# A change to a kernel

A Trainium2 kernel in raw Bass. Each change is traced through the code before it is run; then its result is given, and at the end why.

## The inputs

The reference program's inputs, by name, type and shape:

~~~text
x: float32 [4, 48, 48, 128]
L0_conv_in_proj_w: float32 [512, 128]
L0_conv_conv_w: float32 [256, 1, 3, 3]
L0_conv_conv_b: float32 [256]
L0_conv_x_proj_w: float32 [4, 40, 256]
L0_conv_dt_proj_w: float32 [4, 256, 8]
L0_conv_dt_proj_b: float32 [4, 256]
L0_conv_A_logs: float32 [1024, 16]
L0_conv_Ds: float32 [1024]
L0_conv_norm_g: float32 [256]
L0_conv_norm_b: float32 [256]
L0_conv_out_proj_w: float32 [128, 256]
L0_ffn_sigma: float32 [16]
L0_ffn_phi: float32 [4096, 16]
L0_ffn_M_u: float32 [4, 3, 128, 128]
L0_ffn_M_phi_plus: float32 [4, 16, 128, 128]
L0_ffn_M_phi_minus: float32 [4, 16, 128, 128]
L0_ffn_log_weights: float32 [4]
L0_ffn_gumbel: float32 [4]
L1_conv_fw0: float32 [128, 128, 32, 2]
L1_conv_fw1: float32 [128, 128, 32, 2]
L1_conv_w1: float32 [128, 512]
L1_conv_b1: float32 [512]
L1_conv_w2: float32 [512, 128]
L1_conv_b2: float32 [128]
L1_ffn_gate_w: float32 [64, 128]
L1_ffn_gate_b: float32 [64]
L1_ffn_weight1: float32 [64, 129, 512]
L1_ffn_weight2: float32 [64, 513, 128]
L2_conv_w_qkv: float32 [128, 384]
L2_conv_w_out: float32 [128, 128]
L2_conv_b_out: float32 [128]
L2_ffn_gate_w: float32 [64, 128]
L2_ffn_gate_b: float32 [64]
L2_ffn_weight1: float32 [64, 129, 512]
L2_ffn_weight2: float32 [64, 513, 128]
L3_conv_alpha_in: float32 [1]
L3_conv_beta_in: float32 [1]
L3_conv_W_la: float32 [128, 128]
L3_conv_b_la: float32 [128]
L3_conv_W_ga: float32 [128, 128]
L3_conv_b_ga: float32 [128]
L3_conv_W_lb: float32 [128, 128]
L3_conv_b_lb: float32 [128]
L3_conv_W_gb: float32 [128, 128]
L3_conv_b_gb: float32 [128]
L3_conv_alpha_o: float32 [1]
L3_conv_beta_o: float32 [1]
L3_conv_W_go: float32 [128, 128]
L3_conv_b_go: float32 [128]
L3_conv_W_lo: float32 [128, 128]
L3_conv_b_lo: float32 [128]
L3_ffn_router_w: float32 [128, 8]
L3_ffn_router_b: float32 [8]
L3_ffn_expert_w: float32 [8, 128, 128]
L3_ffn_expert_b: float32 [8, 128]
~~~

## The kernel

This version passes the check below. Parts that the changes do not touch are left out, as marked.

~~~python
from contextlib import ExitStack
import numpy as np
import concourse.bass as bass
from concourse import mybir
P = 128
B, H, W, C = 4, 48, 48, 128
S = H * W
T = B * S
G = T // 256
GB = G // B
HALF = S // 2
F32 = mybir.dt.float32
# ... lines 13 to 30 left out
class Signals:
    def __init__(self, nc, stage, names):
        self.nc = nc
        self.named = {n: nc.alloc_semaphore(f"{stage}_{n}") for n in names.split()}
        self.all = list(self.named.values())
    def __getitem__(self, name):
        return self.named[name]
    def clear(self):
        for s in self.all:
            self.nc.gpsimd.sem_clear(s)
        self.nc.all_engine_barrier()
    def release(self):
        for s in self.all:
            self.nc.release_semaphore(s)
    def end(self):
        self.clear()
        self.release()
def bc(ap, shape):
    return ap.to_broadcast(shape)
def layer_norm(nc, name, X, XN, eps):
    NT = 2 * G
    BY_DVE, STEP = 36, 12
    with ExitStack() as ctx:
        st = ctx.enter_context(nc.sbuf_tensor(name + "_stats", [P, NT, 6], F32))
        mean = ctx.enter_context(nc.sbuf_tensor(name + "_mean", [P, NT], F32))
        var = ctx.enter_context(nc.sbuf_tensor(name + "_var", [P, NT], F32))
# ... lines 57 to 102 left out
def norm_and_turn(nc, name, X, XN, eps, ident=None, out_of=None, stores=()):
# ... lines 104 to 106 left out
    with ExitStack() as ctx:
        def sb(n, shape):
            return ctx.enter_context(nc.sbuf_tensor(f"{name}_{n}", shape, F32))
        st = sb("stats", [P, NT, 6])
        mean, var, std, rstd, shift = (sb(n, [P, NT]) for n in "mean var std rstd shift".split())
        epst = sb("eps", [P, 1])
        ps = ctx.enter_context(nc.psum_tensor(name + "_ps", [P, 8, 512], F32)) if out_of is not None else None
# ... lines 114 to 124 left out
        with nc.Block() as block:
# ... lines 126 to 131 left out
                        sp.wait_ge(s["held"], -(-tiles // 4))
# ... lines 133 to 136 left out
            def _(dve):
# ... lines 138 to 152 left out
                def scale(part):
# ... lines 154 to 171 left out
            def _(act):
                def scale(part):
# ... lines 174 to 208 left out
        ps = ctx.enter_context(nc.psum_tensor(name + "_ps", [P, 2, 512], F32))
# ... lines 210 to 249 left out
def bias_rows(nc, ctx, name, biases):
    widths = [int(np.prod(b.shape)) for b in biases]
    total = sum(widths)
    rows = ctx.enter_context(nc.sbuf_tensor(name + "_bias", [P, total], F32R))
    ones = ctx.enter_context(nc.sbuf_tensor(name + "_ones", [P, P], F32R))
    with nc.sbuf_tensor(name + "_raw", [33, 2, total], F32) as raw, nc.sbuf_tensor(name + "_plain", [P, total], F32) as plain:
# ... lines 256 to 258 left out
        with nc.Block() as block:
            @block.vector
            def _(dve):
                dve.memset(plain[:, :], 0.0).then_inc(s["cleared"], 1)
                dve.wait_ge(s["cleared"], 1)
                dve.tensor_copy(rows[:, :], plain[:, :]).then_inc(s["cleared"], 1)
# ... lines 265 to 270 left out
            def _(act):
                act.wait_ge(s["cleared"], 2)
                act.activation(rows[0:1, :], raw[0:1, 0, :], ACT.Copy).then_inc(s["high"], 1)
                act.activation(raw[32:33, 1, :].bitcast(F32R), raw[32:33, 0, :], ACT.Copy).then_inc(s["high"], 1)
        s.end()
    return ones, [rows[:, a:a + n] for a, n in zip(at, widths)]
R_ORDER = 384
NCH = S // R_ORDER
D2 = 2
NST = 16
# ... lines 281 to 287 stand in the diff
def window(ap, section):
    k, n = section
    if k % 2 == 0:
        return ap[:, n * WIN:(n + 1) * WIN].rearrange("p (a b) -> p a b", b=48)
    return ap.rearrange("p (h w) -> p w h", w=W)[:, n * 16:(n + 1) * 16, :]
def window_cuts(d):
    bank_edge = 512 if d == 0 else 256
    edges = sorted({0, WIN, bank_edge, bank_edge // 48 * 48, -(-bank_edge // 48) * 48})
    return list(zip(edges, edges[1:]))
def selective_scan_mixer(nc, xt_dram, x_in, x_out, w, rows):
    with ExitStack() as ctx:
        def sb(name, shape, dt=F32):
            return ctx.enter_context(nc.sbuf_tensor("ss_" + name, shape, dt))
        win = sb("win", [P, 512])
        convw = sb("convw", [P, D2, 9])
        convb = sb("convb", [P, D2])
        xpw = sb("xpw", [P, D2, 160])
        wtap = sb("wtap", [P, 9, P])
        XTpad = sb("xtpad", [P, 50, 50])
        dtw = sb("dtw", [96, 4, 256])
        a_neg = sb("a_neg", [P, 4, D2, NST])
        ds = sb("ds", [P, 4, D2])
        dsum = sb("dsum", [P, D2])
        ng = sb("ng", [P, D2])
        nb = sb("nb", [P, D2])
        wout = sb("wout", [P, D2, P])
        ident = sb("ident", [P, P])
        zero = sb("zero", [P, P], BF16)
        over = sb("over", [P, P])
        eps = sb("eps", [P, 1])
        xb = sb("xb", [P, 18, C])
        xc = sb("xc", [P, D2, S])
        y = sb("y", [P, D2, S])
        XT = sb("xt", [P, S])
        sz = sb("sz", [P, D2, S])
        dtr = sb("dtr", [96, S])
        dt = sb("dt", [P, 2, D2, WIN])
        dtu = sb("dtu", [P, 2, D2, WIN])
# ... lines 326 to 331 stand in the diff
            n = int(np.prod(shape))
            names = "abcd"[:len(shape)]
            kw = {c: s for c, s in zip(names, shape)}
            return work[:, at:at + n].rearrange(f"p ({' '.join(names)}) -> p {' '.join(names)}", **kw)
        size = DEEP * D2 * WIN
        drive, hid, weighed = (part(n * size, [DEEP, D2, WIN]) for n in range(3))
        xpad, rowsb = part(0, [D2, 50, 50]), part(2 * size, [S])
        sq, sd = part(0, [D2, S]), part(2 * S, [S])
        load_all(nc, "ss_weights", [
            (win[:, :], w["win"]), (convw[:, :, :], w["convw"]), (convb[:, :], w["convb"]),
            (wtap[:, :, :].rearrange("p t d -> p (t d)"), spread(w["convrow"], 9 * P)),
            (xpw[:, :, :], w["xpw"]), (dtw[:, :, :], w["dtw"]),
# ... lines 344 to 350 stand in the diff
        with nc.Block() as block:
            @block.sync
            def _(sp):
                sp.dma_start(XT[:, :], xt_dram[:, 0:S]).then_inc(s1["loaded"], 16)
            @block.scalar
            def _(act):
                act.activation(a_neg[:, :, :, :], a_neg[:, :, :, :], ACT.Exp).then_inc(exp_ready, 1)
            @block.vector
            def _(dve):
                ch = Chain(dve, own)
                dve.memset(zero[:, :], 0.0)
                dve.memset(over[:, :], 1.0 / 256)
                dve.memset(eps[:, :], 1e-5)
                dve.memset(dtr[32:64, :], 1.0)
                dve.memset(XTpad[:, :, :], 0.0)
                dve.tensor_tensor(wtap[:, :, :], wtap[:, :, :], bc(win[:, None, P:2 * P], [P, 9, P]), ALU.mult)
                ch.link(dve.tensor_tensor(dsum[:, :], ds[:, 0, :], ds[:, 1, :], ALU.add))
                for k in (2, 3):
                    ch.link(dve.tensor_tensor(dsum[:, :], dsum[:, :], ds[:, k, :], ALU.add))
# ... lines 370 to 376 stand in the diff
            scan_windows(nc, s2, s1, b, held)
            s2.clear()
            norm_gate_project(nc, s3, b, held)
            s3.clear()
        s1.clear()
        for s in (s1, s2, s3):
            s.release()
def project_and_convolve(nc, s, scan, b, v):
    ps, xc, y, win, wtap, XT, XTpad, xpad, rowsb, convw, convb, xpw, dsum, dtr, sz = (v[n] for n in "ps xc y win wtap XT XTpad xpad rowsb convw convb xpw dsum dtr sz".split())
    dtw, dt, dtu, ringb, ringc, rows = (v[n] for n in "dtw dt dtu ringb ringc rows".split())
# ... lines 387 to 395 left out
    with nc.Block() as block:
        @block.sync
        def _(sp):
            for c in range(NCH):
                sp.wait_ge(s["even_kept"], c + 1)
                sp.dma_start(rows[0:64, at(c)], rowsb[0:64, at(c)]).then_inc(scan["first_stored" if c < AHEAD else "even_stored"], 16)
                if c == AHEAD:
                    sp.wait_ge(scan["first_stored"], 16 * AHEAD)
                    for t in range(2):
                        sp.dma_start(ringb[:, t, :], bass.AP(rows.tensor, t * S, [[0, P], [1, WIN]])).then_inc(scan[f"b{t}"], 16)
                    sp.dma_start(ringc[:, 0, :], bass.AP(rows.tensor, 32 * S, [[0, P], [1, WIN]])).then_inc(scan["c0"], 16)
            sp.wait_ge(s["odd_kept"], NCH)
# ... lines 408 to 414 stand in the diff
            pool.wait_ge(s["loaded"], 16)
            pool.tensor_copy(XTpad[:, 1:49, 1:49], XT[:, :].rearrange("p (h w) -> p h w", w=W)).then_inc(s["framed"], 1)
        @block.tensor
        def _(pe):
            pe.wait_ge(s["loaded"], 16)
            for c in range(NCH):
                pe.matmul(ps[:, c, 0:R], win[:, 0:P], XT[:, at(c)], start=True, stop=True).then_inc(s["projected"], 1)
            for n, c in enumerate(LATE):
                pe.wait_ge(s["padded"], n + 1)
                pe.matmul(ps[:, n, 0:R], win[:, P:2 * P], XT[:, at(c)], start=True, stop=True).then_inc(s["projected"], 1)
            def gate(n):
                c, d = n // D2, n % D2
                if n >= 6:
                    pe.wait_ge(s["zgated"], n - 5)
                pe.matmul(ps[:, n % 6, 0:R], win[:, (2 + d) * P:(3 + d) * P], XT[:, at(c)], start=True, stop=True).then_inc(s["zed"], 1)
            def step_input(m):
                if m >= 2:
# ... lines 432 to 437 stand in the diff
                    pe.wait_ge(s["gated"], c - 1)
                for t in range(9):
                    i, j = t // 3, t % 3
                    ins = pe.matmul(ps[:, 6 + c % 2, 0:R], wtap[:, t, :], XTpad[:, 8 * c + i:8 * c + i + 8, j:j + W], start=t == 0, stop=t == 8)
                ins.then_inc(s["convolved"], 1)
                if c == 0:
                    pe.wait_ge(s["padded"], NCH + len(LATE))
                for n in range(4 * c, 4 * c + 4):
                    gate(n)
            for c in range(NCH):
# ... lines 448 to 453 left out
                for lo, hi, bank in ((0, 128, 2 * (c % 3)), (128, 160, 2 * (c % 3) + 1)):
                    for d in range(D2):
                        ins = pe.matmul(ps[0:hi - lo, bank, 0:R], xpw[:, d, lo:hi], xc[:, d, at(c)], start=d == 0, stop=d == 1)
# ... lines 457 to 512 left out
        def _(dve):
# ... lines 514 to 527 left out
            for d in range(D2):
                dve.wait_ge(s["gated"], ON_PE + NCH if d == 0 else D2 * NCH)
                dve.tensor_scalar(y[:, d, :], xc[:, d, :], dsum[:, d:d + 1], None, ALU.mult)
            across = rowsb[64:128, :].rearrange("p (w h) -> p h w", h=H)
            ranks = dtr[64:96, :].rearrange("p (w h) -> p h w", h=H)
            for c in range(NCH):
                dve.wait_ge(s["made"], c + 1)
                dve.tensor_copy(across[:, 8 * c:8 * c + 8, :], ps[64:128, 2 * (c % 3), 0:R].rearrange("p (h w) -> p h w", w=W)).then_inc(s["odd_kept"], 1)
                dve.wait_ge(s["even_kept"], c + 1)
                dve.tensor_copy(ranks[:, 8 * c:8 * c + 8, :], dtr[0:32, at(c)].rearrange("p (h w) -> p h w", w=W))
                if c >= NCH - D2 - 1 and c < NCH - 1:
                    d = c - (NCH - D2 - 1)
                    dve.wait_ge(scan["soft"], d + 1)
                    dve.scalar_tensor_tensor(dt[:, 0, d, :], dt[:, 0, d, :], 0.0, dtu[:, 0, d, :], ALU.max, ALU.add).then_inc(scan["added"], 1)
                    dve.wait_ge(scan["added"], d + 1)
                    dve.tensor_tensor(dtu[:, 0, d, :], dt[:, 0, d, :], xc[:, d, 0:WIN], ALU.mult).then_inc(scan["dt_ready"], 1)
def scan_windows(nc, s, pre, b, v):
# ... lines 545 to 556 stand in the diff
    PARTS = WIN // SIDE
    INPUT_AT, SUM_AT = (4, 5, 6, 7, 8, 9), (10, 11, 12, 13, 14)
    JOBS = len(INPUT_AT) + len(SUM_AT)
    EXP_AT, LOG_AT, READY_AT, SUM_LAST_AT = (6, 9), (7, 10), (11, 13), 12
    FIRST_Y, KEEP_AT = 5, (1, 2)
    def kept_jobs(i, n):
# ... lines 563 to 568 stand in the diff
            for stage, states in enumerate((INPUT_AT, SUM_AT)):
                if n in states:
                    m = states.index(n)
                    return i + 1, stage, m // PARTS, m % PARTS * SIDE, kept_jobs(i + 1, len(INPUT_AT) * stage + m + 1)
        return None
    def pieces(ap, section, d):
        source = window(ap, section)
        for a, e in window_cuts(d):
            if a % 48 == 0 and e % 48 == 0:
                yield d * WIN + a, d * WIN + e, source[:, a // 48:e // 48, :]
            else:
                yield d * WIN + a, d * WIN + e, source[:, a // 48, a % 48:a % 48 + e - a]
    with nc.Block() as block:
        @block.sync
        def _(sp):
            def load(ring, t, half, sem):
                k, n = SECTIONS[t // NST]
                row = 64 * (k % 2) + 32 * half + NST * (k // 2) + t % NST
                sp.dma_start(ring[:, t % RING, :], bass.AP(rows.tensor, row * S + n * WIN, [[0, P], [1, WIN]])).then_inc(s[f"{sem}{t % RING}"], 16)
# ... lines 588 to 599 left out
            for t in range(STATES):
# ... lines 601 to 605 left out
                if t == RING:
                    for n in range(S // P):
                        sp.dma_start(xb[:, n, :], x_in[bass.ds(b * S + n * P, P), :]).then_inc(s["kept_x"], 16)
                if t == 2 * RING:
                    sp.dma_start(XT[:, :], xt_dram[:, bass.ds(b * S + S, S)]).then_inc(pre["loaded"], 16)
            sp.wait_ge(s["kept_x"], 16 * S // P)
            sp.wait_ge(pre["loaded"], 16)
        @block.tensor
        def _(pe):
            def step_input(i, d, at):
                k, n = SECTIONS[i]
                weights = dtw[:, k, d * P:(d + 1) * P]
                return pe.matmul(side, weights, dtr[:, n * WIN + at:n * WIN + at + SIDE], start=True, stop=True)
            def step_sum(i, d, at):
                pe.wait_ge(s["soft"], D2 * i + d + 1)
                pe.matmul(side, ident[:, :], dt[:, i % 2, d, at:at + SIDE], start=True, stop=False, skip_group_check=True)
                return pe.matmul(side, ident[:, :], dtu[:, i % 2, d, at:at + SIDE], start=False, stop=True, skip_group_check=True)
            def beside(t):
                if job(t):
                    i, stage, d, at, _ = job(t)
                    pe.wait_ge(s["decayed"], 2 * t + 1)
                    (step_input, step_sum)[stage](i, d, at).then_inc(s["z_full"], 1)
# ... lines 628 to 635 stand in the diff
                    for a, e, rhs in list(pieces(y[:, d, :], SECTIONS[i], d))[part]:
                        pe.matmul(acc[:, a:e], ident[:, :], rhs, start=False, stop=False, skip_group_check=True)
                pe.wait_ge(s["weighted"], t + 1)
                pe.wait_ge(s["pool_weighted"], t + 1)
                if n == 0:
                    if i:
                        pe.wait_ge(s["kept"], D2 * (i - 1) + 1)
                    add_weighed(t, 0, 0, 512)
                    if i:
                        pe.wait_ge(s["kept"], D2 * i)
                    pe.matmul(ps[:, 1, :], zero[:, :], bc(zero[:, None, :], [P, 4, P]), start=True, stop=False, skip_group_check=True)
                else:
                    add_weighed(t, 0, 0, 512)
                add_weighed(t, 0, 512, WIN)
                add_weighed(t, 1, 0, 256).then_inc(s["summed"], 1)
                add_weighed(t, 1, 256, WIN).then_inc(s["summed"], 1)
        @block.scalar
        def _(act):
            def keep_step(t):
                i, stage, d, at, count = job(t)
                act.wait_ge(s["z_full"], count)
                if stage:
                    act.activation(dt[:, i % 2, d, at:at + SIDE], side, ACT.Copy).then_inc(s["z_kept"], 1)
                else:
                    act.activation(dt[:, i % 2, d, at:at + SIDE], side, ACT.Relu)
                    act.activation(dtu[:, i % 2, d, at:at + SIDE], side, ACT.Abs).then_inc(s["z_kept"], 1)
            def exp_step(i, d):
                act.wait_ge(s["z_kept"], kept_jobs(i, PARTS * (d + 1)))
                act.activation(dtu[:, i % 2, d, :], dtu[:, i % 2, d, :], ACT.Exp, scale=-1.0).then_inc(s["exponent"], 1)
            def log_step(i, d):
                act.wait_ge(s["exponent"], D2 * i + d + 1)
                act.activation(dtu[:, i % 2, d, :], dtu[:, i % 2, d, :], ACT.Ln, bias=1.0).then_inc(s["soft"], 1)
            def decays(t, d):
                i, n = t // NST, t % NST
                if n == 0 and i == 0:
                    act.wait_ge(s["added"], d + 1)
                elif n == 0:
                    act.wait_ge(s["z_kept"], kept_sums(i, d))
                    if d:
                        act.wait_ge(s["sum_last"], i)
                if t:
                    act.wait_ge(s["scanned"], 2 * t + d - 1)
                act.activation(decay[d], dt[:, i % 2, d, :], ACT.Exp, scale=a_neg[:, SECTIONS[i][0], d, n:n + 1]).then_inc(s["decayed"], 1)
            def copy_c(t):
# ... lines 680 to 688 stand in the diff
                act.activation(last[:, :, t % NST], hid[:, t % DEEP, :, end], ACT.Copy).then_inc(s["ended"], 1)
            def keep_sums(i, d):
                act.wait_ge(s["summed"], 2 * NST * (i + 1) - 1 + d)
# ... lines 692 to 697 stand in the diff
                if job(t):
                    keep_step(t)
                if t:
                    copy_c(t - 1)
                decays(t, 1)
                if t:
# ... lines 704 to 709 stand in the diff
                    if n in LOG_AT:
                        log_step(i + 1, LOG_AT.index(n))
            copy_c(LAST)
            for d in range(D2):
                keep_sums(len(SECTIONS) - 1, d)
# ... lines 715 to 727 stand in the diff
            for t in range(STATES):
                i, n = t // NST, t % NST
                step = -1 if SECTIONS[i][0] >= 2 else 1
# ... lines 731 to 736 stand in the diff
                        dve.wait_ge(s["weighted"], t - DEEP + 1)
                        dve.wait_ge(s["pool_weighted"], t - DEEP + 1)
                        dve.wait_ge(s["ended"], t - DEEP + 1)
                    start = 0.0 if i % NWIN == 0 else last[:, d, n:n + 1]
                    dve.tensor_tensor_scan(hid[:, t % DEEP, d, ::step], decay[d][:, ::step], drive[:, t % DEEP, d, ::step], start, ALU.mult, ALU.add).then_inc(s["scanned"], 1)
                    if d == 0 and t:
                        weigh(t - 1)
            weigh(LAST)
        @block.gpsimd
        def _(pool):
            def drive_state(t):
                if t > LAST:
                    return
                if t % NST == 0:
                    pool.wait_ge(s["dt_ready"], D2 * (t // NST + 1))
                pool.wait_ge(s[f"b{t % RING}"], 16 * (t // RING + 1))
# ... lines 753 to 765 stand in the diff
            def weigh_input(i, d):
                pool.wait_ge(s["z_kept"], kept_sums(i, d))
                if d:
                    pool.wait_ge(s["sum_last"], i)
                out = dtu[:, i % 2, d, :].rearrange("p (a b) -> p a b", b=48)
                pool.tensor_tensor(out, dt[:, i % 2, d, :].rearrange("p (a b) -> p a b", b=48), window(xc[:, d, :], SECTIONS[i]), ALU.mult).then_inc(s["dt_ready"], 1)
            drive_state(0)
            drive_state(1)
            for t in range(STATES):
                i, n = t // NST, t % NST
                drive_state(t + 2)
                weigh(t)
                if i + 1 < len(SECTIONS):
                    if n == SUM_LAST_AT:
                        pool.wait_ge(s["soft"], D2 * (i + 1) + 2)
                        z = dt[:, (i + 1) % 2, 1, WIN - SIDE:WIN]
                        pool.tensor_tensor(z, z, dtu[:, (i + 1) % 2, 1, WIN - SIDE:WIN], ALU.add).then_inc(s["sum_last"], 1)
                    if n in READY_AT:
                        weigh_input(i + 1, READY_AT.index(n))
def norm_gate_project(nc, s, b, v):
    ps, y, xb, over, eps, ng, nb, wout, x_out = (v[n] for n in "ps y xb over eps ng nb wout x_out".split())
    sq, sd, sz = v["sq"], v["sd"], v["sz"]
# ... lines 788 to 791 left out
    with nc.Block() as block:
# ... lines 793 to 840 left out
        def _(dve):
# ... lines 842 to 845 left out
            def scale(c):
# ... lines 847 to 855 left out
                dve.tensor_tensor(out, out, ps[:, 6 + c % 2, 0:R].rearrange("p (n c) -> p n c", c=C), ALU.add).then_inc(s["added"], 1)
# ... lines 857 to 875 left out
NEDGE = 4
# ... lines 877 to 882 left out
SEG_TRIOS = tuple(n // TRIO for n in SEG_SLOTS)
# ... lines 884 to 891 left out
PART_ROWS = (2 * SEG_SLOTS[0], 2 * (SLOTS_F - SEG_SLOTS[0]))
# ... lines 893 to 897 left out
def spectral_unit(nc, x_dram, out_dram, w, scratch):
# ... lines 899 to 901 left out
    with ExitStack() as held:
        def part(name, shape, dt=F32):
            return held.enter_context(nc.sbuf_tensor("fq_" + name, shape, dt))
# ... lines 905 to 910 left out
        ps = held.enter_context(nc.psum_tensor("fq_ps", [P, 8, 512], F32))
# ... lines 912 to 920 left out
def taps_to_bins(nc, w, x_dram, ps, U, turned, fe, fa, sign, far, far_r, mats, lags, wgt, root, taps_dram):
    GROUPS_K, RING_T = NK // 4, 8
    flat = U[:, :, :, :].rearrange("p g t c -> p (g t) c")
# ... lines 924 to 930 left out
    with ExitStack() as ctx:
        def sb(name, shape):
            return ctx.enter_context(nc.sbuf_tensor("bw_" + name, shape, F32))
# ... lines 934 to 1043 left out
                    dve.tensor_scalar(total_m, raw, wgt[0:raw.shape[0], 0:1], None, ALU.mult).then_inc(s["summed"], 1)
# ... lines 1045 to 1049 left out
def to_bins(nc, w, ps, U, turned, fe, fa, mats, lags, wgt, bins_dram, mats_dram):
    CG = C // 8
    RING_B = 4
    PHASES = 4
    flat = U[:, :, :, :].rearrange("p g t c -> p (g t) c")
# ... lines 1055 to 1071 left out
    with ExitStack() as ctx:
# ... lines 1073 to 1089 left out
        with nc.Block() as block:
            @block.tensor
            def _(pe):
# ... lines 1093 to 1118 left out
                for ph in range(PHASES):
                    for cg in range(CG):
                        turn(ph, cg)
                    last = turned_at(ph, CG - 1, 1)
# ... lines 1123 to 1152 left out
                    dve.scalar_tensor_tensor(total, raw, wgt[0:raw.shape[0], ph + 1:ph + 2], total, ALU.mult, ALU.add).then_inc(s["summed"], 1)
# ... lines 1154 to 1205 left out
def mix_bins(nc, w, bins_dram, taps_dram, mats_dram, prod_dram, back_dram):
# ... lines 1207 to 1210 left out
    LAST = {sum(SEG_TRIOS[:n + 1]) - 1: n for n in range(NEDGE - 1)}
# ... lines 1212 to 1219 left out
    with ExitStack() as ctx:
        def sb(name, shape, dt=F32):
            return ctx.enter_context(nc.sbuf_tensor("mb_" + name, shape, dt))
# ... lines 1223 to 1227 left out
        ps = ctx.enter_context(nc.psum_tensor("mb_ps", [P, 8, 512], F32))
# ... lines 1229 to 1423 left out
def from_bins(nc, w, back_dram, x_dram, out_dram):
# ... lines 1425 to 1427 left out
    with ExitStack() as ctx:
        def sb(name, shape):
            return ctx.enter_context(nc.sbuf_tensor("fb_" + name, shape, F32))
        ff, X = sb("ff", [PART_ROWS[0], 2, 32]), sb("x", [P, HALF_R, B, C])
        Z = sb("z", [PART_ROWS[0], RING_Z, 2, 2, STEP, B * C])
        ps = ctx.enter_context(nc.psum_tensor("fb_ps", [P, 8, 512], F32))
# ... lines 1434 to 1438 left out
        with nc.Block() as block:
# ... lines 1440 to 1479 left out
            def _(dve):
                for i in range(HALF_R):
                    dve.wait_ge(s["made"], i + 1)
                    row = X[:, i, :, :].rearrange("p b c -> p (b c)")
                    dve.tensor_tensor(row, row, ps[:, i % 8, :], ALU.add).then_inc(s["added"], 1)
# ... lines 1485 to 1489 left out
def fourier_mixer(nc, X, xn_dram, w):
    with ExitStack() as ctx:
        def sb(name, shape, dt=F32):
            return ctx.enter_context(nc.sbuf_tensor("ff_" + name, shape, dt))
        with nc.sbuf_tensor("ff_xn", [P, G, 2, C], F32) as XN:
# ... lines 1495 to 1498 left out
        with ExitStack() as inner:
            def part(name, shape):
                return inner.enter_context(nc.sbuf_tensor("ff_" + name, shape, F32))
# ... lines 1502 to 1516 left out
def transform_rows(nc, name, axis, xn_dram, dft, rows, spectrum, fw, weights, fetched):
    with ExitStack() as ctx:
        ps = ctx.enter_context(nc.psum_tensor(name + "_ps", [P, 8, 512], F32))
        s = Signals(nc, name, "loaded0 loaded1 loaded2 loaded3 made kept")
        loaded = s.all[:4]
        flat = spectrum[:, :, :, :].rearrange("c m f r -> c (m f) r")
# ... lines 1523 to 1567 left out
        ps = ctx.enter_context(nc.psum_tensor(name + "_ps", [P, 8, 512], F32))
# ... lines 1569 to 1586 left out
                    dve.tensor_copy(out, ps[:, f % 8, 0:2 * NR].rearrange("c (m r) -> c m r", m=2)).then_inc(s["kept"], 1)
# ... lines 1588 to 1591 left out
        ps = ctx.enter_context(nc.psum_tensor(name + "_ps", [P, 8, 512], F32))
# ... lines 1593 to 1629 left out
                        dve.tensor_copy(HT[:, b * S + n * 384:b * S + (n + 1) * 384], ps[:, 4 + g % 4, 0:384]).then_inc(s["added"], 1)
                    else:
                        out = HT[:, b * S:(b + 1) * S].rearrange("c (h u q) -> c q u h", h=H, u=2)[:, 4 * n:4 * n + 4, :, :]
                        dve.tensor_tensor(out, out, ps[:, 4 + g % 4, 0:384].rearrange("c (q u h) -> c q u h", q=4, u=2), ALU.add).then_inc(s["added"], 1)
        s.end()
def row_mlp(nc, w, HT, X):
    with ExitStack() as ctx:
        def sb(name, shape):
            return ctx.enter_context(nc.sbuf_tensor("mlp_" + name, shape, F32))
        w1, w2, b1 = sb("w1", [P, 512]), sb("w2", [P, 4, C]), sb("b1", [P, 4])
        ones, (b2,) = bias_rows(nc, ctx, "mlp_b", [w["b2"]])
        hid = sb("hid", [P, 2, 4, 256])
        ps = ctx.enter_context(nc.psum_tensor("mlp_ps", [P, 8, 512], F32))
# ... lines 1643 to 1675 left out
                dve.sem_inc(s["added"], 2)
# ... lines 1677 to 1680 left out
                        dve.tensor_tensor(out, out, ps[:, 4 + u, 0:256], ALU.add).then_inc(s["added"], 1)
        s.end()
NE = 64
GE = 4
NPAIR = B // 2
ROWS_E = 32
# ... lines 1687 to 1691 left out
def expert_choice(nc, name, X, w):
    with ExitStack() as ctx:
        def sb(n, shape, dt=F32):
            return ctx.enter_context(nc.sbuf_tensor(f"{name}_{n}", shape, dt))
        ident = sb("ident", [P, P])
        weights = sb("weights", [P, NPAIR, S])
        pooled = sb("pooled", [P, NE, ROWS_E])
        XN = sb("xn", [P, G, 2, C])
# ... lines 1700 to 1708 left out
def expert_weights(nc, name, w, X, XN, weights, ident, pooled, slots, loaded):
# ... lines 1710 to 1713 left out
    with ExitStack() as ctx:
        def sb(n, shape):
            return ctx.enter_context(nc.sbuf_tensor(f"{name}_{n}", shape, F32))
        st = sb("stats", [P, NT, 6])
        mean, var, std, rstd, shift = (sb(n, [P, NT]) for n in "mean var std rstd shift".split())
        eps = sb("eps", [P, 1])
# ... lines 1720 to 1722 left out
        probs, kept = sb("probs", [P, NPAIR, S]), sb("kept", [P, S])
        ps = ctx.enter_context(nc.psum_tensor(name + "_ps", [P, 8, 512], F32))
# ... lines 1725 to 1731 left out
        with nc.Block() as block:
# ... lines 1733 to 1739 left out
            def _(dve):
# ... lines 1741 to 1755 left out
                def scale(part):
# ... lines 1757 to 1789 left out
            def _(act):
                def scale(part):
# ... lines 1792 to 1799 left out
                def hold(i):
                    b, g, ng = chunks[i]
# ... lines 1802 to 1806 left out
                def store(i):
                    b, g, ng = chunks[i]
# ... lines 1809 to 1811 left out
                def exponent(q):
# ... lines 1813 to 1830 left out
            def _(pe):
                def turn(i):
                    b, g, ng = chunks[i]
                    end = 2 * (g + ng) - 1
# ... lines 1835 to 1841 left out
                def gates(i):
                    b, g, ng = chunks[i]
# ... lines 1844 to 1859 left out
        ps = ctx.enter_context(nc.psum_tensor(name + "_ps", [P, 8, 512], F32))
# ... lines 1861 to 1898 left out
def expert_layers(nc, name, w, pooled, outs, slots, loaded):
    NG = NE // GE
    SLOTS = len(loaded)
    with ExitStack() as ctx:
        def sb(n, shape):
            return ctx.enter_context(nc.sbuf_tensor(f"{name}_{n}", shape, F32))
        b1, flat = sb("b1", [P, NE, 4]), sb("flat", [P, 2, 512])
        pre, hid, ident = sb("pre", [P, 2, 4, GE, ROWS_E]), sb("hid", [P, 2, 4, GE, ROWS_E]), sb("ident", [P, P])
        ps = ctx.enter_context(nc.psum_tensor(name + "_ps", [P, 6, 512], F32))
# ... lines 1908 to 1988 left out
def scatter_tokens(nc, name, w, weights, outs, X):
    with ExitStack() as ctx:
        def sb(n, shape):
            return ctx.enter_context(nc.sbuf_tensor(f"{name}_{n}", shape, F32))
        rows, b2 = sb("rows", [P, NPAIR, C]), sb("b2", [P, C])
        ps = ctx.enter_context(nc.psum_tensor(name + "_ps", [P, 8, 512], F32))
# ... lines 1995 to 2030 left out
                        dve.tensor_tensor(out, out, ps[:, (2 * i + h) % 8, 0:m * 256], ALU.add).then_inc(s["added"], 1)
# ... lines 2032 to 2035 left out
def attention(nc, X, xt_dram, max_dram, w):
    with ExitStack() as ctx:
        def sb(n, shape, dt=F32):
            return ctx.enter_context(nc.sbuf_tensor("at_" + n, shape, dt))
        ident = sb("ident", [P, P])
        load_all(nc, "at_ident", [(ident[:, :], w["ident"])])
        with nc.sbuf_tensor("at_xn", [P, G, 2, C], F32) as XN, nc.sbuf_tensor("at_xt", [P, T], F32) as XT:
            norm_and_turn(nc, "at_ln", X[:, :, :, :], XN[:, :, :, :], 1e-6, ident, lambda g: XT[:, g * 256:(g + 1) * 256].rearrange("c (t p) -> c t p", t=2),
                          [(2 * GB * (b + 1), xt_dram[:, b * S:(b + 1) * S], XT[:, b * S:(b + 1) * S]) for b in range(B)])
        wqkv, wout = sb("wqkv", [P, 3 * P]), sb("wout", [P, C])
# ... lines 2046 to 2052 left out
        added = sb("added", [P, 2, 2, R_ORDER])
        ones_v = sb("ones_v", [P, DH])
        ssq, scale = sb("ssq", [P, 2]), sb("scale", [P, 2])
        top, topT = sb("top", [P, 2 * NT_, NCH]), sb("topT", [P, P])
        neg = sb("neg", [P, P])
        kept, inv = sb("kept", [P, 2, R_ORDER // 2]), sb("inv", [P, R_ORDER // 2])
        OT = sb("OT", [P, S])
        xb = high[:, KEYS, :].bitcast(F32)
        squares = probs[:, 0:3, :, :].rearrange("p a h r -> p (a h r)")
        load_all(nc, "at_load", [(wqkv[:, :], w["wqkv"]), (wout[:, :], w["wout"])])
        ps = ctx.enter_context(nc.psum_tensor("at_ps", [P, 8, 512], F32))
        c0 = Signals(nc, "at0", "cleared filled")
# ... lines 2065 to 2083 left out
        held = dict(ps=ps, packs=packs, high=high, top=top, neg=neg, topT=topT, ident=ident, max_dram=max_dram, v=v, added=added, ones_v=ones_v,
# ... lines 2085 to 2138 left out
def project_heads(nc, s, vv, fetched):
    ps, high, xb, qk, vn, ssq, scale, wqkv, squares = (vv[n] for n in "ps high xb qk vn ssq scale wqkv squares".split())
# ... lines 2141 to 2197 left out
def maxima_due(p):
    pairs = NCH * NT_ // 2
    first, last = 5, pairs - 3
    total = 2 * NT_ * NCH
    return 0 if p < first else min(total, (p - first + 1) * total // (last - first))
def pair_of_heads(nc, s, pair, build, vv, following, fetched):
    ps, packs, high, qk, top, neg, topT, ident, max_dram = (vv[n] for n in "ps packs high qk top neg topT ident max_dram".split())
    v, OT, kept, inv, probs, xb, xt_dram, added, ones_v = (vv[n] for n in "v OT kept inv probs xb xt_dram added ones_v".split())
# ... lines 2206 to 2217 left out
        for kind, rows in ROWS.items():
# ... lines 2219 to 2339 left out
                dve.tensor_copy(topT[:, :].bitcast(F32R), ps_bank(ps, 5)[:, 0:P]).then_inc(s["copied"], 1)
# ... lines 2341 to 2364 left out
                pool.tensor_tensor(added[:, p % 2, :, :], probs[:, 2 * p % 4, :, :], probs[:, (2 * p + 1) % 4, :, :], ALU.add).then_inc(s["added"], 1)
# ... lines 2366 to 2386 left out
def global_norm(nc, name, V, alpha, beta, scale, shift):
    with ExitStack() as ctx:
        def sb(n, shape):
            return ctx.enter_context(nc.sbuf_tensor(f"{name}_{n}", shape, F32))
        a, bt, sums, sq, total = sb("a", [P, 1]), sb("bt", [P, 1]), sb("sums", [P, 1]), sb("sq", [P, 4]), sb("total", [P, 1])
        mean, var, over, junk, eps = sb("mean", [P, 1]), sb("var", [P, 1]), sb("over", [P, P]), sb("junk", [P, T // 4]), sb("eps", [P, 1])
        neg = sb("neg", [P, 1])
        ps = ctx.enter_context(nc.psum_tensor(name + "_ps", [P, 2, 512], F32))
        load_all(nc, name + "_load", [(a[:, :], spread(alpha, 1)), (bt[:, :], spread(beta, 1))])
        s = Signals(nc, name, "own summed mean_ready squared total_ready var_ready rooted")
        flat = V[:, :, :, :].rearrange("p g t c -> p (g t c)")
# ... lines 2398 to 2404 left out
                dve.sem_inc(s["summed"], 1)
                dve.wait_ge(s["mean_ready"], 1)
                ch.link(dve.tensor_copy(mean[:, :], ps[:, 0, 0:1]))
                dve.tensor_scalar(neg[:, :], mean[:, :], -1.0, None, ALU.mult).then_inc(s["summed"], 1)
# ... lines 2409 to 2436 left out
        ident = sb("ident", [P, P])
# ... lines 2438 to 2457 left out
def triangle_products(nc, ZT, wab, bab, ones, k_dram, K):
# ... lines 2459 to 2461 left out
    with ExitStack() as ctx:
# ... lines 2463 to 2466 left out
        ps = ctx.enter_context(nc.psum_tensor("tp_ps", [P, 8, 512], F32))
        s = Signals(nc, "tp", "cleared blank staged projected gated multiplied made kept_act kept_dve stored0 stored1 stored2 stored3 loaded")
        flat = zimg[:, :, :].rearrange("p h w -> p (h w)")
# ... lines 2470 to 2560 left out
def triangle_output(nc, ZT, K, ks, kb, wo, bo, ones, ident, X):
    with ExitStack() as ctx:
# ... lines 2563 to 2566 left out
        ps = ctx.enter_context(nc.psum_tensor("to_ps", [P, 2 * U, 512], F32))
        s = Signals(nc, "to", "staged turned kept made gated own added")
        with nc.Block() as block:
            @block.vector
            def _(dve):
                ch = Chain(dve, s["own"])
                def scale(g):
# ... lines 2574 to 2581 left out
                    dve.tensor_tensor(out, out, prod[:, u, :], ALU.add).then_inc(s["added"], 1)
# ... lines 2583 to 2637 left out
def top2_experts(nc, X, w):
    with ExitStack() as ctx:
        def sb(n, shape):
            return ctx.enter_context(nc.sbuf_tensor("moe_" + n, shape, F32))
        ident = sb("ident", [P, P])
# ... lines 2643 to 2646 left out
        XT = sb("xt", [P, T])
# ... lines 2648 to 2650 left out
        ps = ctx.enter_context(nc.psum_tensor("moe_ps", [P, 8, 512], F32))
# ... lines 2652 to 2697 left out
def mix_experts(nc, ctx, ps, X, XT, ident, gates, blocks, ew, ew_high, ew_low):
# ... lines 2699 to 2714 left out
    with nc.Block() as block:
# ... lines 2716 to 2742 left out
        def _(act):
# ... lines 2744 to 2746 left out
            def scale(v, t):
# ... lines 2748 to 2803 left out
                    dve.tensor_tensor(out, out, sums[:, v % 2, t, :], ALU.add).then_inc(s["added"], 1)
# ... lines 2805 to 2854 left out
def metaformer(nc, w, out):
# ... lines 2856 to 2859 left out
    x1, x2, rows, channels, maxima = scratch("x1", [T, C]), scratch("x2", [T, C]), scratch("rows", [T, C]), scratch("channels", [P, T + S]), scratch("maxima", [2 * NT_, P])
    with nc.sbuf_tensor("m0_xt", [P, T], F32) as XT:
# ... lines 2862 to 2877 left out
def frequency_tables():
# ... lines 2879 to 2884 left out
        length, rows = around * RES, np.arange(ROWS_T >> n)
        kept = np.arange(0 if n == NEDGE - 1 else ROWS_T >> (n + 1), ROWS_T >> n)
# ... lines 2887 to 2904 left out
    last = np.zeros((PART_ROWS[0], 2, 32))
# ... lines 2906 to 2914 left out
def layout(inputs):
# ... lines 2916 to 2919 left out
    ident = np.eye(P, dtype=np.float32)
# ... lines 2921 to 2924 left out
    rows = [xp[(e, e + 2), DTR + NST * t:DTR + NST * (t + 1)].reshape(2 * NST, 256) for e in range(2) for t in range(2)]
    dtw = np.zeros((96, 4, 256), np.float32)
# ... lines 2927 to 2955 left out
    both = np.full(NF, 2.0)
# ... lines 2957 to 3014 left out
~~~

## The check

Each version is built for the chip and then run in the instruction-level simulator with its race detector on. The run must end, and the outputs must be finite and agree with the reference within bounds. A version can fail by a data race, a semaphore race, a deadlock, NaN or inf, wrong values, a read of memory that it has not written, or a refusal by the build. The simulator fills memory that was never written with NaN and refuses most reads of bytes that still belong to an earlier tile. The race detector takes semaphore waits and drains, with what follows from them, as order. Queue order serves between TensorE's matmuls and transposes, except in the row-tile case below; on another engine it does not order a compute instruction's write after an earlier compute instruction's read, whatever the distance. It also counts as data races, when nothing orders them, two engines on one PSUM bank and 32-partition quadrant, reads included; two matmuls from different row tiles of one tiling mode into one bank and quadrant; and two Pool instructions in which different Q7 cores both read or both write the same 16 partitions, the cores being counted from each operand's start partition. A wait on an engine's compute instruction covers its earlier compute instructions. Most reads of SBUF or PSUM bytes last written under another tensor's name are refused, padding included.

## Change 1, to the kernel above

~~~diff
--- before.py
+++ after.py
@@ -281,7 +281,9 @@
 DTR = 8
 WIN = 768
 NWIN = S // WIN
-SPLIT = 576
+SPLIT = 512
+TAIL = WIN - P
+FIRST_DRAWN = 2
 SECTIONS = [(k, n) for k in range(4) for n in (range(NWIN) if k < 2 else reversed(range(NWIN)))]
 STATES = len(SECTIONS) * NST
 RING, DEEP = 4, 3
@@ -326,6 +328,10 @@
         ringb = sb("ringb", [P, RING, WIN])
         ringc = sb("ringc", [P, RING, WIN])
         last = sb("last", [P, D2, NST])
+        spare = XTpad[:, :, :].rearrange("p a b -> p (a b)")
+        b_turned = spare[:, 0:NWIN * 4 * NST].rearrange("p (n k r) -> p n k r", n=NWIN, k=2)
+        diag = spare[:, 256:256 + 2 * P].rearrange("p (a c) -> p a c", a=2)
+        dtu_turned = spare[:, 512:512 + 4 * P].rearrange("p (a d c) -> p a d c", a=2, d=D2)
         work = sb("work", [P, 3 * DEEP * D2 * WIN])
         ps = ctx.enter_context(nc.psum_tensor("ss_ps", [P, 8, 512], F32))
         def part(at, shape):
@@ -344,7 +350,7 @@
             (a_neg[:, :, :, :], w["a_log"]), (ds[:, :, :], w["ds"]), (ng[:, :], w["ng"]), (nb[:, :], w["nb"]),
             (wout[:, :, :], w["wout"]), (ident[:, :], w["ident"])])
         s1 = Signals(nc, "ss1", "loaded framed projected padded cleared conv_own conv_done convolved gated zed zgated made even_kept odd_kept")
-        s2 = Signals(nc, "ss2", "b0 b1 b2 b3 c0 c1 c2 c3 first_stored even_stored odd_stored kept_x copied driven decayed scanned weighted pool_weighted ended summed kept z_full z_kept sum_last exponent soft added dt_ready")
+        s2 = Signals(nc, "ss2", "b0 b1 b2 b3 c0 c1 c2 c3 first_stored even_stored odd_stored kept_x copied driven decayed scanned weighted pool_weighted ended summed kept z_full z_kept sum_last exponent soft added dt_ready b_made b_kept dtu_made dtu_kept diag_made drawn drawn_kept")
         s3 = Signals(nc, "ss3", "mean centred squared varied logged sd_ready normed gated summed added stored")
         s0 = Signals(nc, "ss0", "own exp_ready")
         own, exp_ready = s0["own"], s0["exp_ready"]
@@ -370,7 +376,7 @@
                 dve.wait_ge(exp_ready, 1)
                 ch.link(dve.tensor_scalar(a_neg[:, :, :, :], a_neg[:, :, :, :], -1.0, None, ALU.mult))
         s0.end()
-        held = dict(win=win, wtap=wtap, XTpad=XTpad, xpad=xpad, convw=convw, convb=convb, xpw=xpw, dsum=dsum, xt_dram=xt_dram, ps=ps, xc=xc, y=y, dtw=dtw, a_neg=a_neg, zero=zero, ident=ident, drive=drive, hid=hid, weighed=weighed, ringb=ringb, ringc=ringc, rowsb=rowsb, x_in=x_in, dt=dt, dtu=dtu, dtr=dtr, last=last, rows=rows, xb=xb, over=over, eps=eps, ng=ng, nb=nb, wout=wout, XT=XT, x_out=x_out, sq=sq, sd=sd, sz=sz)
+        held = dict(win=win, wtap=wtap, XTpad=XTpad, xpad=xpad, convw=convw, convb=convb, xpw=xpw, dsum=dsum, xt_dram=xt_dram, ps=ps, xc=xc, y=y, dtw=dtw, a_neg=a_neg, zero=zero, ident=ident, drive=drive, hid=hid, weighed=weighed, ringb=ringb, ringc=ringc, rowsb=rowsb, b_turned=b_turned, diag=diag, dtu_turned=dtu_turned, x_in=x_in, dt=dt, dtu=dtu, dtr=dtr, last=last, rows=rows, xb=xb, over=over, eps=eps, ng=ng, nb=nb, wout=wout, XT=XT, x_out=x_out, sq=sq, sd=sd, sz=sz)
         with nc.Fori(0, B) as b:
             project_and_convolve(nc, s1, s2, b, held)
             s1.clear()
@@ -408,7 +414,8 @@
             sp.dma_start(rows[64:128, :], rowsb[64:128, :]).then_inc(scan["odd_stored"], 16)
         @block.gpsimd
         def _(pool):
-            for n, edge in enumerate((xpad[:, :, 0, :], xpad[:, :, 49, :], xpad[:, :, :, 0], xpad[:, :, :, 49])):
+            edges = [xpad[:, :, 0, :], xpad[:, :, 49, :], xpad[:, :, :, 0], xpad[:, :, :, 49]]
+            for n, edge in enumerate(edges + [XTpad[:, 0, :], XTpad[:, 49, :], XTpad[:, :, 0], XTpad[:, :, 49]]):
                 if n:
                     pool.wait_ge(s["cleared"], n)
                 pool.memset(edge, 0.0).then_inc(s["cleared"], 1)
@@ -432,6 +439,7 @@
                     pe.wait_ge(scan["z_kept"], m - 1)
                 d, h = m // 2, m % 2
                 pe.matmul(ps[:, 6 + m % 2, 0:R], dtw[0:64, 0, d * P:(d + 1) * P], dtr[0:64, at(h)], start=True, stop=True).then_inc(scan["z_full"], 1)
+            pe.wait_ge(s["cleared"], 8)
             pe.wait_ge(s["framed"], 1)
             for c in range(ON_PE):
                 if c >= 2:
@@ -545,12 +553,12 @@
     ps, xc, y, dtw, a_neg, zero, ident = (v[n] for n in "ps xc y dtw a_neg zero ident".split())
     drive, hid, weighed, ringb, ringc, dt, dtu, dtr, last, rows = (v[n] for n in "drive hid weighed ringb ringc dt dtu dtr last rows".split())
     xb, x_in, XT, xt_dram = v["xb"], v["x_in"], v["XT"], v["xt_dram"]
+    rowsb, b_turned, diag, dtu_turned = v["rowsb"], v["b_turned"], v["diag"], v["dtu_turned"]
     flat = ps[:, :, :].rearrange("p b n -> p (b n)")
     acc = flat[:, 0:D2 * WIN]
     decay = [flat[:, 1536 + d * 1024:1536 + d * 1024 + WIN] for d in range(D2)]
     spread_c = flat[:, 4096 - SPLIT:4096]
-    IN_BANK = 512
-    OVER = SPLIT - IN_BANK
+    drawn_ps = flat[:, 4096 - SPLIT - D2 * P:4096 - SPLIT].rearrange("p (d c) -> p d c", d=D2)
     LAST = STATES - 1
     SIDE = 256
     side = flat[:, 1536 + WIN:1536 + WIN + SIDE]
@@ -563,6 +571,10 @@
         return 2 * D2 + JOBS * (i - 1) + n
     def kept_sums(i, d):
         return kept_jobs(i, len(INPUT_AT) + min(PARTS * (d + 1), len(SUM_AT)))
+    def is_drawn(t):
+        return t <= LAST and t % NST >= FIRST_DRAWN
+    def drawn_by(t):
+        return t // NST * (NST - FIRST_DRAWN) + max(0, t % NST + 1 - FIRST_DRAWN)
     def job(t):
         i, n = t // NST, t % NST
         if i + 1 < len(SECTIONS):
@@ -628,8 +640,33 @@
             def add_weighed(t, d, a, e):
                 n = t % NST
                 return pe.matmul(acc[:, d * WIN + a:d * WIN + e], ident[:, :], weighed[:, t % DEEP, d, a:e], start=n == 0 and e - a == 512, stop=n == NST - 1, skip_group_check=True)
+            def turn_input(i):
+                pe.wait_ge(s["dt_ready"], D2 * (i + 1))
+                if i:
+                    pe.wait_ge(s["drawn_kept"], drawn_by(i * NST - 1))
+                for d in range(D2):
+                    ins = pe.transpose(drawn_ps[:, d, :], dtu[:, i % 2, d, TAIL:WIN], ident[:, :])
+                ins.then_inc(s["dtu_made"], 1)
+            def draw(t):
+                i = t // NST
+                pe.wait_ge(s["diag_made"], drawn_by(t))
+                pe.wait_ge(s["dtu_kept"], i + 1)
+                if drawn_by(t) > 1:
+                    pe.wait_ge(s["drawn_kept"], drawn_by(t) - 1)
+                for d in range(D2):
+                    ins = pe.matmul(drawn_ps[:, d, :], dtu_turned[:, i % 2, d, :], diag[:, t % 2, :], start=True, stop=True, skip_group_check=True)
+                ins.then_inc(s["drawn"], 1)
+            for n in range(NWIN):
+                ins = pe.transpose(spread_c[:, n * P:(n + 1) * P], rowsb[:, n * WIN + TAIL:(n + 1) * WIN], ident[:, :])
+            ins.then_inc(s["b_made"], 1)
+            turn_input(0)
+            draw(FIRST_DRAWN)
             for t in range(STATES):
                 i, n = t // NST, t % NST
+                if n == NST - 2 and i + 1 < len(SECTIONS):
+                    turn_input(i + 1)
+                if is_drawn(t + 3):
+                    draw(t + 3)
                 beside(t + 2)
                 if 0 <= n - FIRST_Y < 3 * D2:
                     d, part = (n - FIRST_Y) // 3, (slice(0, 1), slice(1, 3), slice(3, 4))[(n - FIRST_Y) % 3]
@@ -680,9 +717,19 @@
                 act.wait_ge(s[f"c{t % RING}"], 16 * (t // RING + 1))
                 if t:
                     act.wait_ge(s["weighted"], t)
-                act.activation(spread_c[:, OVER:], ringc[:, t % RING, OVER:SPLIT], ACT.Copy).then_inc(s["copied"], 1)
-                act.wait_ge(s["scanned"], 2 * t + 2)
-                act.activation(spread_c[:, 0:OVER], ringc[:, t % RING, 0:OVER], ACT.Copy).then_inc(s["copied"], 1)
+                act.activation(spread_c, ringc[:, t % RING, 0:SPLIT], ACT.Copy).then_inc(s["copied"], 1)
+            def keep_input(i):
+                act.wait_ge(s["dtu_made"], i + 1)
+                act.activation(dtu_turned[:, i % 2, :, :], drawn_ps, ACT.Copy).then_inc(s["dtu_kept"], 1)
+            def keep_drawn(t):
+                act.wait_ge(s["drawn"], drawn_by(t))
+                if t >= DEEP:
+                    act.wait_ge(s["scanned"], 2 * (t - DEEP) + 2)
+                act.activation(drive[:, t % DEEP, :, TAIL:WIN], drawn_ps, ACT.Copy).then_inc(s["drawn_kept"], 1)
+            def make_diag(t):
+                k, n = SECTIONS[t // NST]
+                row = NST * (k // 2) + t % NST
+                act.activation(diag[:, t % 2, :], ident[:, :], ACT.Copy, scale=b_turned[:, n, k % 2, row:row + 1]).then_inc(s["diag_made"], 1)
             def keep_end(t):
                 act.wait_ge(s["scanned"], 2 * t + 2)
                 end = 0 if SECTIONS[t // NST][0] >= 2 else WIN - 1
@@ -692,6 +739,9 @@
                 order = "p a b -> p a b" if SECTIONS[i][0] % 2 == 0 else "p a b -> p b a"
                 total = acc[:, d * WIN:(d + 1) * WIN].rearrange("p (a b) -> p a b", b=48)
                 act.activation(window(y[:, d, :], SECTIONS[i]).rearrange(order), total.rearrange(order), ACT.Copy).then_inc(s["kept"], 1)
+            act.wait_ge(s["b_made"], 1)
+            act.activation(b_turned[:, :, :, :], spread_c[:, 0:NWIN * P].rearrange("p (n k h r) -> p n k h r", n=NWIN, k=2, h=2)[:, :, :, 0, :], ACT.Copy).then_inc(s["b_kept"], 1)
+            act.wait_ge(s["b_kept"], 1)
             for t in range(STATES):
                 i, n = t // NST, t % NST
                 decays(t, 0)
@@ -704,6 +754,12 @@
                     keep_end(t - 1)
                 if i and n in KEEP_AT:
                     keep_sums(i - 1, KEEP_AT.index(n))
+                if n == 0:
+                    keep_input(i)
+                if is_drawn(t + 1):
+                    keep_drawn(t + 1)
+                if is_drawn(t + 2):
+                    make_diag(t + 2)
                 if i + 1 < len(SECTIONS):
                     if n in EXP_AT:
                         exp_step(i + 1, EXP_AT.index(n))
@@ -715,13 +771,12 @@
         @block.vector
         def _(dve):
             def weigh(t):
-                dve.wait_ge(s["copied"], 2 * t + 2)
+                dve.wait_ge(s["copied"], t + 1)
                 dve.wait_ge(s["scanned"], 2 * t + 2)
-                if t < LAST:
-                    dve.wait_ge(s["decayed"], 2 * t + 4)
                 if t >= DEEP:
                     dve.wait_ge(s["summed"], 2 * (t - DEEP) + 2)
                 else:
+                    dve.wait_ge(s["b_made"], 1)
                     dve.wait_ge(s["even_stored"], 16 * (NCH - 2))
                     dve.wait_ge(s["odd_stored"], 16)
                 dve.tensor_tensor(weighed[:, t % DEEP, :, 0:SPLIT], hid[:, t % DEEP, :, 0:SPLIT], bc(spread_c[:, None, :], [P, D2, SPLIT]), ALU.mult).then_inc(s["weighted"], 1)
@@ -731,6 +786,8 @@
                 for d in range(D2):
                     dve.wait_ge(s["decayed"], 2 * t + d + 1)
                     dve.wait_ge(s["driven"], 2 * t + d + 1)
+                    if d == 0 and is_drawn(t):
+                        dve.wait_ge(s["drawn_kept"], drawn_by(t))
                     if d == 0 and job(t):
                         dve.wait_ge(s["z_kept"], job(t)[4])
                     if d == 0 and t >= DEEP:
@@ -753,13 +810,15 @@
                 for d in range(D2):
                     if t >= DEEP:
                         pool.wait_ge(s["scanned"], 2 * (t - DEEP) + d + 1)
-                    pool.tensor_tensor(drive[:, t % DEEP, d, :], dtu[:, t // NST % 2, d, :], ringb[:, t % RING, :], ALU.mult).then_inc(s["driven"], 1)
+                    end = TAIL if is_drawn(t) else WIN
+                    pool.tensor_tensor(drive[:, t % DEEP, d, 0:end], dtu[:, t // NST % 2, d, 0:end], ringb[:, t % RING, 0:end], ALU.mult).then_inc(s["driven"], 1)
             def weigh(t):
                 pool.wait_ge(s["scanned"], 2 * t + 2)
                 pool.wait_ge(s[f"c{t % RING}"], 16 * (t // RING + 1))
                 if t >= DEEP:
                     pool.wait_ge(s["summed"], 2 * (t - DEEP) + 2)
                 else:
+                    pool.wait_ge(s["b_made"], 1)
                     pool.wait_ge(s["odd_stored"], 16)
                     pool.wait_ge(s["even_stored"], 16 * (NCH - 2))
                 pool.tensor_tensor(weighed[:, t % DEEP, :, SPLIT:WIN], hid[:, t % DEEP, :, SPLIT:WIN], bc(ringc[:, t % RING, None, SPLIT:WIN], [P, D2, WIN - SPLIT]), ALU.mult).then_inc(s["pool_weighted"], 1)
~~~

### Trace

1. The diff in order.
- Constants: `SPLIT` 576→512, `TAIL`=640, `FIRST_DRAWN`=2.
- Views of `XTpad`: `b_turned` (columns 0–191), `diag` (256–511), `dtu_turned` (512–1023).
- Seven new s2 semaphores, and three more entries in `held`.
- Pool: eight edge memsets instead of four. PE waits `cleared` 8.
- Scan: `drawn_ps` replaces the `OVER` split. Helpers `is_drawn` and `drawn_by` are added.
- PE: `turn_input`, `draw`, and three `rowsb` transposes into `spread_c`.
- ACT: one-piece `copy_c`, plus `keep_input`, `keep_drawn`, `make_diag` and the `b_turned` copy.
- DVE: `weigh` waits `copied` t+1, drops `decayed` 2t+4 and gains `b_made`. The scan gains `drawn_kept`.
- Pool: `drive` is cut at 640 for drawn states; `weigh` gains `b_made`.

2. Views. `XTpad` has 2500 columns. `b_turned` needs 3·64=192, `diag` 256 and `dtu_turned` 512, ending at 1024. All lie inside one tensor, so no foreign-name read arises. The setup memset of `XTpad` covers it the first time. Afterwards the scan dirties edge cells, and the four new memsets followed by `pe.wait_ge(s["cleared"], 8)` restore the frame before the convolution, while the pool copy fills the interior under `framed`. These views hold.

3. `rowsb` and `weighed`. `rowsb` starts at 2·size=9216 in `work`, where `weighed` also starts. The transposes read it, and the first three `weigh` calls on DVE and on Pool overwrite it. Both now wait `b_made` 1, and the increment sits on the last transpose. That write-after-read is closed.

4. PSUM map, 512 fp32 columns per bank. `acc` is 0–1535 (banks 0–2). `decay[0]` is 1536–2303 (bank 3 and the lower half of bank 4). `side` is 2304–2559 (upper half of bank 4). `decay[1]` is 1536+1024=2560 to 3327, so bank 5 and columns 3072–3327, the lower half of bank 6. `spread_c` is now 3584–4095, all of bank 7. `drawn_ps` is 4096−512−256=3328 to 3583, the upper half of bank 6. Thus `drawn_ps` and the tail of `decay[1]` share bank 6 on all 128 partitions.

5. The removed waits. The old 64-column `OVER` part of `spread_c` lay in bank 6; the wait `scanned` 2t+2 before its copy and `decayed` 2t+4 before the weigh dealt with that bank. With `spread_c` wholly in bank 7, `copy_c` waits `weighted` t and `weigh` waits `copied` t+1, so bank 7 alternates properly. The `b_turned` read of bank 7 precedes `copy_c(0)` through `b_kept`, and the transposes precede it through `b_made`. Bank 7 is fine; the question moves to the new tenant of bank 6.

6. Does anything order `drawn_ps` traffic against `decay[1]`? First trip. PE issues the transposes of `turn_input(0)` into bank 6 after `dt_ready` 2. ACT, after `b_made`, runs the `b_turned` copy, `decays(0,0)` and then `decays(0,1)`, which writes `decay[1]` after `added` 2. `b_made` is incremented before `turn_input(0)`, and `decays(0,1)` waits on neither `dtu_made` nor anything later on PE; `job(0)` is None. Those two writes are unordered.

7. Same trip, ACT against DVE. After `decays(0,1)`, ACT reaches `keep_input(0)`: it waits `dtu_made` 1 and reads `drawn_ps`. DVE runs `scan(0,1)`, which waits `decayed` 2 and `driven` 2 and reads `decay[1]` through bank 6. The scan does not wait `dtu_kept`, and `keep_input(0)` does not wait `scanned` 2. Both become eligible when `decays(0,1)` completes.

8. Does a steady trip repair it? Take ACT iteration t=8 (section 0). After `decays(8,1)` comes `keep_end(7)`, waiting `scanned` 16, then `keep_drawn(9)`, waiting `drawn` drawn_by(9)=8 and `scanned` 2·6+2=14, and it reads bank 6. DVE `scan(8,1)` waits `decayed` 18 and `driven` 18. Its new wait is `if d == 0 and is_drawn(t)`, namely `drawn_kept` drawn_by(8)=7, made in ACT iteration 7. So `keep_drawn(9)` and `scan(8,1)` have no edge either way.

9. PE against DVE as well: `draw(10)` waits `diag_made` 9 (ACT iteration 8, after `decays(8,1)`) and `drawn_kept` 8. Neither implies `scanned` 18, the increment of `scan(8,1)`, so the matmul may write bank 6 during that scan's read. By contrast `side` in bank 4 is bracketed: `beside(t)` waits `decayed` 2t+1 and `scan(t,0)` waits `z_kept job(t)[4]`. Bank 6 has no such pair.

10. The Trainium skill's PSUM page says engines must be kept apart by bank and quadrant, not by address, and that even reads colliding with reads raise an error and mostly return wrong data. Disjoint columns therefore do not excuse it, and the check counts it.

11. Could it hang earlier? `draw(2)` waits `diag_made` 1 from ACT iteration 0, which needs only `dtu_kept` first. `draw(t+3)` in PE iteration t needs ACT iteration t+1, whose waits reach `scanned` 2t+2 and `weighted` t; those need `summed` only from older trips. In the first section n=14 makes `turn_input(1)` wait `dt_ready` 4, whose Pool work needs `z_kept` through job 14, kept by ACT iteration 14 from PE trip 12. `drawn_kept` 14 comes from `draw(15)` in trip 12. No cycle.

12. Data and legality. Pool writes `drive` columns 0–639, ACT writes 640–767, and the scan waits `drawn_kept` for both halves. `diag[t % 2]` is rewritten by `make_diag(t+2)` after `keep_drawn(t+1)`, which covers `draw(t)`. The transposes and matmuls are fp32, 128 columns, inside one bank. Pool touches no PSUM in the printed lines. Nothing is refused here.

13. Forecast: the values are consistent and the waits terminate, but bank 6 is shared unordered. It first shows in the opening trip between `turn_input(0)` or `keep_input(0)` and `decays(0,1)` or `scan(0,1)`, then recurs at each drawn state. A PSUM bank race should be reported first.

Verdict before the run: it fails with a data race (chance of passing: 4 in 100).

### Result

The version failed with a data race.

~~~text
PsumBankConflict: PSUM bank conflict (core 0): Activation WRITE(ss_ps) and the earlier PE WRITE(ss_ps) both use PSUM bank 6, partitions 0-31, and nothing orders them: the earlier instruction is PE instruction #154 and engine Activation is only synchronized with PE instructions through #152.
Prior Instruction I-2096 :  PE Matmult out=[dt.float32@ss_ps_set+3456:[[4096, 128], [1, 128]]] in=[dt.float32@ss_ident_set:[[128, 128], [1, 128]], dt.float32@ss_dtu_set+1408:[[3072, 128], [1, 128]]] start_tensor_calc=True stop_tensor_calc=True is_transpose=True tile_size=(128, 128) tile_position=(0, 0)  update:S[ss2_dtu_made]++1
Current Instruction I-4622 : ACT Activation wait:S[ss2_added]>=2 out=[dt.float32@ss_ps_set+2560:[[4096, 128], [1, 768]]] in=[dt.float32@ss_dt_set+768:[[3072, 128], [1, 768]], 0, dt.float32@ss_a_neg_set+16:[[128, 128], [1, 1]], 0] func=ActivationFunctionType.Exp  update:S[ss2_decayed]++1
~~~

## Trying a fix

Step 6 found this pair: PE #154, a `turn_input(0)` transpose at column 3456, and `decays(0,1)` at columns 2560 to 3327 share bank 6. A repair must put all `drawn_ps` traffic between `decays(t,1)` and `scan(t,1)`, which also closes steps 7 to 9.

~~~diff
--- before.py
+++ after.py
@@ -643,4 +643,5 @@
             def turn_input(i):
                 pe.wait_ge(s["dt_ready"], D2 * (i + 1))
+                pe.wait_ge(s["decayed"], 2 * i * NST + 2)
                 if i:
                     pe.wait_ge(s["drawn_kept"], drawn_by(i * NST - 1))
@@ -651,4 +652,5 @@
                 i = t // NST
                 pe.wait_ge(s["diag_made"], drawn_by(t))
+                pe.wait_ge(s["decayed"], 2 * t)
                 pe.wait_ge(s["dtu_kept"], i + 1)
                 if drawn_by(t) > 1:
@@ -666,7 +668,7 @@
                 if n == NST - 2 and i + 1 < len(SECTIONS):
                     turn_input(i + 1)
+                beside(t + 2)
                 if is_drawn(t + 3):
                     draw(t + 3)
-                beside(t + 2)
                 if 0 <= n - FIRST_Y < 3 * D2:
                     d, part = (n - FIRST_Y) // 3, (slice(0, 1), slice(1, 3), slice(3, 4))[(n - FIRST_Y) % 3]
@@ -789,4 +791,8 @@
                     if d == 0 and is_drawn(t):
                         dve.wait_ge(s["drawn_kept"], drawn_by(t))
+                    if d == 1 and n == 0:
+                        dve.wait_ge(s["dtu_kept"], i + 1)
+                    if d == 1 and is_drawn(t + 1):
+                        dve.wait_ge(s["drawn_kept"], drawn_by(t + 1))
                     if d == 0 and job(t):
                         dve.wait_ge(s["z_kept"], job(t)[4])
~~~

PE enters bank 6 only after `decays(t,1)`, ACT empties it, `scan(t,1)` waits for that, and the next `decays` waits for the scan. The new risk is a deadlock: `keep_step(t + 2)` precedes `decays(t + 2, 1)`, so `beside(t + 2)` now comes before `draw(t + 3)`. The section edges and `keep_sums` trace without a cycle. A fault hidden in left-out lines remains possible. Chance of passing: 83 in 100.

The patched version passed the check.

The run confirms the added order, though not on a chip, and the build and values pass. The patch cures the fault: bank 6 now passes in turn from `decays(t,1)` to PE, ACT and `scan(t,1)`. It gives up the overlap of `draw(t + 1)` and `keep_drawn(t + 1)` with `scan(t,1)`. The sentence above that a repair "must" put the traffic between `decays(t,1)` and `scan(t,1)` is too strict: the bank rule would as well allow it between `scan(t,1)` and `decays(t+1,1)`, or in a bank that no other engine uses at that time. The older `d == 0` wait on `drawn_kept` now adds no order. No hunk was tested alone.

## Why change 1 failed

The rule is in the message and in the Trainium skill's PSUM page: engines are kept apart per bank and quadrant, whatever the columns. Before change 1 the `OVER` columns used this bank, guarded by `scanned` 2t+2 before the copy and `decayed` 2t+4 before the weigh. That page says a colliding ScalarE write is mostly dropped, so a chip would be harmed whenever the two overlap (not run).

The trace in hindsight. The forecast was right. Step 6 decided it, on the bank map of step 4: it named the very pair in the message. Two steps are false. Step 3 says the first three `weigh` calls overwrite `rowsb`: the third writes slot 2 of `weighed`, which begins 3072 columns after the common start, past the 2304 columns of `rowsb`, so only the first two do. Step 11 says of `draw(2)`: "which needs only `dtu_kept` first". ACT reaches `make_diag(2)` after waits that include `added` 1 and 2 and `dtu_made` 1; the verdict rests on neither. The counts in steps 8 and 9 recompute: `drawn` 8, `scanned` 14, `decayed` 18, `drawn_kept` 7, `diag_made` 9. The later pairs of steps 7 to 9 were not reported; the patched version orders them by the `decayed` waits on PE and the `dtu_kept` and `drawn_kept` waits before `scan(t,1)`. That step 11 finds no cycle in the failing version was not tested by a run.

To carry over. When a change puts a new PSUM region beside an old one, map both to banks and 32-partition quadrants and, for each pair of engines that share a bank and quadrant, look for an order in each direction, by a wait or by a chain of waits. Check in particular what the waits removed in the same change had been guarding there.
